# Reordering of the second-phase step across the tensor, scalar, vector and pool engines

A Trainium2 kernel in raw Bass, reviewed for correctness before it was run.

## The reference

~~~python
import numpy as np
import jax
import jax.numpy as jnp
def _softmax(x, axis=-1):
    return jax.nn.softmax(x, axis=axis)
def _gelu(x):
    return jax.nn.gelu(x, approximate=True)
def _silu(x):
    return jax.nn.silu(x)
def _sigmoid(x):
    return jax.nn.sigmoid(x)
def _layernorm(x, axis=-1, eps=1e-05):
    m = jnp.mean(x, axis=axis, keepdims=True)
    v = jnp.var(x, axis=axis, keepdims=True)
    return (x - m) / jnp.sqrt(v + eps)
def _scatter_add(tgt, idx, src, axis=0):
    return tgt.at[idx].add(src)
def _segment_sum(src, seg, n):
    return jax.ops.segment_sum(src, seg, n)
kernel_name = 'mk_gps_d1_gnn_r8_305a37'
def setup_inputs(seed: int=0):
    np.random.seed(seed)
    _w = jnp.asarray
    def _rec_inputs():
        import jax
        import jax.numpy as jnp
        _gk = jax.random.key(seed)
        x = -0.0003713 + 1 * jax.random.normal(jax.random.fold_in(_gk, 1), (12500, 256), jnp.float32)
        src = jax.random.randint(jax.random.fold_in(_gk, 2), (200000,), 0, 12500, jnp.int32)
        dst = jnp.minimum((12500 * jax.random.uniform(jax.random.fold_in(_gk, 3), (200000,)) ** 2.0).astype(jnp.int32), 99999)
        _o = jnp.argsort(dst, stable=True)
        src = src[_o]
        dst = dst[_o]
        return (x, src, dst)
    x, src, dst = _rec_inputs()
    def _L0_gnn_setup():
        import jax, jax.numpy as jnp
        import numpy as np
        N, IN_CH, HEADS, OUT_CH, E = (6250, 256, 4, 64, 100000)
        key = jax.random.key(seed)
        k1, k2, k3, k4, k5 = jax.random.split(key, 5)
        x = jax.random.normal(k1, (N, IN_CH), dtype=jnp.float32)
        edge_index = jax.random.randint(k2, (2, E), 0, N, dtype=jnp.int64)
        bw = float(np.sqrt(6.0 / (IN_CH + HEADS * OUT_CH)))
        ba = float(np.sqrt(6.0 / (HEADS + OUT_CH)))
        weight = jax.random.uniform(k3, (IN_CH, HEADS * OUT_CH), jnp.float32, -bw, bw)
        attn_l = jax.random.uniform(k4, (HEADS, OUT_CH), jnp.float32, -ba, ba)
        attn_r = jax.random.uniform(k5, (HEADS, OUT_CH), jnp.float32, -ba, ba)
        return {'x': x, 'edge_index': edge_index, 'weight': weight, 'attn_l': attn_l, 'attn_r': attn_r}
    _L0_gnn_all = _L0_gnn_setup()
    _L0_gnn_in = {k: v for k, v in _L0_gnn_all.items() if k in ('weight', 'attn_l', 'attn_r')}
    del _L0_gnn_all
    def _L0_mix_setup():
        import jax, jax.numpy as jnp
        import numpy as np
        NHEAD = 8
        ATT_EPS = 1e-06
        LN_EPS = 1e-05
        def _layernorm(x, g, b):
            mu = jnp.mean(x, axis=-1, keepdims=True)
            var = jnp.mean(jnp.square(x - mu), axis=-1, keepdims=True)
            return (x - mu) * jax.lax.rsqrt(var + LN_EPS) * g + b
        key = jax.random.key(seed)
        ks = jax.random.split(key, 7)
        N, L, C = (4, 2048, 256)
        s = 1.0 / np.sqrt(C)
        return {'x': jax.random.normal(ks[0], (N, L, C), jnp.float32), 'Wq': jax.random.normal(ks[1], (C, C), jnp.float32) * s, 'Wk': jax.random.normal(ks[2], (C, C), jnp.float32) * s, 'Wv': jax.random.normal(ks[3], (C, C), jnp.float32) * s, 'Wm': jax.random.normal(ks[4], (C, C), jnp.float32) * s, 'W1': jax.random.normal(ks[5], (2 * C, 2 * C), jnp.float32) * (1.0 / np.sqrt(2 * C)), 'W2': jax.random.normal(ks[6], (2 * C, C), jnp.float32) * (1.0 / np.sqrt(2 * C)), 'g1': jnp.ones((C,), jnp.float32), 'b1': jnp.zeros((C,), jnp.float32), 'g2': jnp.ones((C,), jnp.float32), 'b2': jnp.zeros((C,), jnp.float32)}
    _L0_mix_all = _L0_mix_setup()
    _L0_mix_in = {k: v for k, v in _L0_mix_all.items() if k in ('Wq', 'Wk', 'Wv', 'Wm', 'W1', 'W2', 'g1', 'b1', 'g2', 'b2')}
    del _L0_mix_all
    def _L0_ffn_setup():
        import jax, jax.numpy as jnp
        import numpy as np
        B, A = (512, 8)
        IN, OUT = (256, 256)
        SH1, SH2 = (256, 128)
        EH1, EH2 = (128, 64)
        E, TOPK = (4, 2)
        def _shared_mlp(x, W1, b1, W2, b2, W3, b3):
            h = jax.nn.relu(x @ W1 + b1)
            h = jax.nn.relu(h @ W2 + b2)
            return h @ W3 + b3
        def _experts_mlp(x, eW1, eb1, eW2, eb2, eW3, eb3):
            h = jax.nn.relu(jnp.einsum('baf,efh->ebah', x, eW1) + eb1[:, None, None, :])
            h = jax.nn.relu(jnp.einsum('ebah,ehg->ebag', h, eW2) + eb2[:, None, None, :])
            o = jnp.einsum('ebag,ego->ebao', h, eW3) + eb3[:, None, None, :]
            return jnp.moveaxis(o, 0, -1)
        key = jax.random.key(seed)
        ks = jax.random.split(key, 16)
        s = 0.05
        return {'x': jax.random.normal(ks[0], (B, A, IN), jnp.float32), 'sW1': jax.random.normal(ks[1], (IN, SH1), jnp.float32) * s, 'sb1': jnp.zeros((SH1,), jnp.float32), 'sW2': jax.random.normal(ks[2], (SH1, SH2), jnp.float32) * s, 'sb2': jnp.zeros((SH2,), jnp.float32), 'sW3': jax.random.normal(ks[3], (SH2, OUT), jnp.float32) * s, 'sb3': jnp.zeros((OUT,), jnp.float32), 'eW1': jax.random.normal(ks[4], (E, IN, EH1), jnp.float32) * s, 'eb1': jnp.zeros((E, EH1), jnp.float32), 'eW2': jax.random.normal(ks[5], (E, EH1, EH2), jnp.float32) * s, 'eb2': jnp.zeros((E, EH2), jnp.float32), 'eW3': jax.random.normal(ks[6], (E, EH2, OUT), jnp.float32) * s, 'eb3': jnp.zeros((E, OUT), jnp.float32), 'gW': jax.random.normal(ks[7], (IN, E), jnp.float32) * s, 'gb': jnp.zeros((E,), jnp.float32)}
    _L0_ffn_all = _L0_ffn_setup()
    _L0_ffn_in = {k: v for k, v in _L0_ffn_all.items() if k in ('sW1', 'sb1', 'sW2', 'sb2', 'sW3', 'sb3', 'eW1', 'eb1', 'eW2', 'eb2', 'eW3', 'eb3', 'gW', 'gb')}
    del _L0_ffn_all
    return {'x': x, 'src': src, 'dst': dst, 'L0_gnn_weight': _L0_gnn_in['weight'], 'L0_gnn_attn_l': _L0_gnn_in['attn_l'], 'L0_gnn_attn_r': _L0_gnn_in['attn_r'], 'L0_mix_Wq': _L0_mix_in['Wq'], 'L0_mix_Wk': _L0_mix_in['Wk'], 'L0_mix_Wv': _L0_mix_in['Wv'], 'L0_mix_Wm': _L0_mix_in['Wm'], 'L0_mix_W1': _L0_mix_in['W1'], 'L0_mix_W2': _L0_mix_in['W2'], 'L0_mix_g1': _L0_mix_in['g1'], 'L0_mix_b1': _L0_mix_in['b1'], 'L0_mix_g2': _L0_mix_in['g2'], 'L0_mix_b2': _L0_mix_in['b2'], 'L0_ffn_sW1': _L0_ffn_in['sW1'], 'L0_ffn_sb1': _L0_ffn_in['sb1'], 'L0_ffn_sW2': _L0_ffn_in['sW2'], 'L0_ffn_sb2': _L0_ffn_in['sb2'], 'L0_ffn_sW3': _L0_ffn_in['sW3'], 'L0_ffn_sb3': _L0_ffn_in['sb3'], 'L0_ffn_eW1': _L0_ffn_in['eW1'], 'L0_ffn_eb1': _L0_ffn_in['eb1'], 'L0_ffn_eW2': _L0_ffn_in['eW2'], 'L0_ffn_eb2': _L0_ffn_in['eb2'], 'L0_ffn_eW3': _L0_ffn_in['eW3'], 'L0_ffn_eb3': _L0_ffn_in['eb3'], 'L0_ffn_gW': _L0_ffn_in['gW'], 'L0_ffn_gb': _L0_ffn_in['gb']}
def reference(x, src, dst, L0_gnn_weight, L0_gnn_attn_l, L0_gnn_attn_r, L0_mix_Wq, L0_mix_Wk, L0_mix_Wv, L0_mix_Wm, L0_mix_W1, L0_mix_W2, L0_mix_g1, L0_mix_b1, L0_mix_g2, L0_mix_b2, L0_ffn_sW1, L0_ffn_sb1, L0_ffn_sW2, L0_ffn_sb2, L0_ffn_sW3, L0_ffn_sb3, L0_ffn_eW1, L0_ffn_eb1, L0_ffn_eW2, L0_ffn_eb2, L0_ffn_eW3, L0_ffn_eb3, L0_ffn_gW, L0_ffn_gb):
    import jax
    import jax.numpy as jnp
    def _L0_gnn_ref(x, edge_index, weight, attn_l, attn_r):
        import jax, jax.numpy as jnp
        import numpy as np
        N, IN_CH, HEADS, OUT_CH, E = (6250, 256, 4, 64, 100000)
        heads, out_ch = attn_l.shape
        n = x.shape[0]
        xt = jnp.matmul(x, weight).reshape(-1, heads, out_ch)
        row, col = (edge_index[0], edge_index[1])
        alpha_l = jnp.einsum('ehd,hd->eh', xt[row], attn_l)
        alpha_r = jnp.einsum('ehd,hd->eh', xt[col], attn_r)
        alpha = jax.nn.softmax(jax.nn.leaky_relu(alpha_l + alpha_r, 0.01), axis=1)
        tmp = jnp.einsum('nh,nhd->nd', alpha[:n], xt[col[:n]])
        out = jnp.broadcast_to(tmp[:, None, :], (n, heads, out_ch))
        return out.reshape(n, heads * out_ch)
    def _L0_mix_ref(x, Wq, Wk, Wv, Wm, W1, W2, g1, b1, g2, b2):
        import jax, jax.numpy as jnp
        import numpy as np
        NHEAD = 8
        ATT_EPS = 1e-06
        LN_EPS = 1e-05
        def _layernorm(x, g, b):
            mu = jnp.mean(x, axis=-1, keepdims=True)
            var = jnp.mean(jnp.square(x - mu), axis=-1, keepdims=True)
            return (x - mu) * jax.lax.rsqrt(var + LN_EPS) * g + b
        N, L, C = x.shape
        H = NHEAD
        D = C // H
        q = (x @ Wq).reshape(N, L, H, D)
        k = (x @ Wk).reshape(N, L, H, D)
        v = (x @ Wv).reshape(N, L, H, D)
        Q = jax.nn.elu(q) + 1.0
        K = jax.nn.elu(k) + 1.0
        v = v / L
        KV = jnp.einsum('nshd,nshv->nhdv', K, v)
        Z = 1.0 / (jnp.einsum('nlhd,nhd->nlh', Q, K.sum(axis=1)) + ATT_EPS)
        msg = jnp.einsum('nlhd,nhdv,nlh->nlhv', Q, KV, Z) * L
        msg = msg.reshape(N, L, C) @ Wm
        msg = _layernorm(msg, g1, b1)
        h = jnp.concatenate([x, msg], axis=-1) @ W1
        h = jax.nn.relu(h) @ W2
        msg = _layernorm(h, g2, b2)
        return x + msg
    def _L0_ffn_ref(x, sW1, sb1, sW2, sb2, sW3, sb3, eW1, eb1, eW2, eb2, eW3, eb3, gW, gb):
        import jax, jax.numpy as jnp
        import numpy as np
        B, A = (512, 8)
        IN, OUT = (256, 256)
        SH1, SH2 = (256, 128)
        EH1, EH2 = (128, 64)
        E, TOPK = (4, 2)
        def _shared_mlp(x, W1, b1, W2, b2, W3, b3):
            h = jax.nn.relu(x @ W1 + b1)
            h = jax.nn.relu(h @ W2 + b2)
            return h @ W3 + b3
        def _experts_mlp(x, eW1, eb1, eW2, eb2, eW3, eb3):
            h = jax.nn.relu(jnp.einsum('baf,efh->ebah', x, eW1) + eb1[:, None, None, :])
            h = jax.nn.relu(jnp.einsum('ebah,ehg->ebag', h, eW2) + eb2[:, None, None, :])
            o = jnp.einsum('ebag,ego->ebao', h, eW3) + eb3[:, None, None, :]
            return jnp.moveaxis(o, 0, -1)
        all_out = _experts_mlp(x, eW1, eb1, eW2, eb2, eW3, eb3)
        shared = _shared_mlp(x, sW1, sb1, sW2, sb2, sW3, sb3)
        gates = jax.nn.softmax(x @ gW + gb, axis=-1)
        topv, topi = jax.lax.top_k(gates, TOPK)
        topw = jax.nn.softmax(topv, axis=-1)
        sel = jnp.take_along_axis(all_out, topi[:, :, None, :], axis=-1)
        gated = jnp.sum(sel * topw[:, :, None, :], axis=-1)
        return shared + gated
    edge_index = jnp.stack([src, dst])
    xn = _layernorm(x, axis=-1)
    x = x + _L0_gnn_ref(xn, edge_index, L0_gnn_weight, L0_gnn_attn_l, L0_gnn_attn_r) + _L0_mix_ref(xn[None], L0_mix_Wq, L0_mix_Wk, L0_mix_Wv, L0_mix_Wm, L0_mix_W1, L0_mix_W2, L0_mix_g1, L0_mix_b1, L0_mix_g2, L0_mix_b2)[0]
    x = x + _L0_ffn_ref(_layernorm(x, axis=-1)[None], L0_ffn_sW1, L0_ffn_sb1, L0_ffn_sW2, L0_ffn_sb2, L0_ffn_sW3, L0_ffn_sb3, L0_ffn_eW1, L0_ffn_eb1, L0_ffn_eW2, L0_ffn_eb2, L0_ffn_eW3, L0_ffn_eb3, L0_ffn_gW, L0_ffn_gb)[0]
    return x
_drawn_inputs = setup_inputs
def setup_inputs(seed=0):
    import zlib
    import numpy as np
    out = dict(_drawn_inputs(seed))
    spreads = {'L0_mix_g1': (1.0, 0.2),
     'L0_mix_b1': (0.0, 0.1),
     'L0_mix_g2': (1.0, 0.2),
     'L0_mix_b2': (0.0, 0.1),
     'L0_ffn_sb1': (0.0, 0.8),
     'L0_ffn_sb2': (0.0, 0.445),
     'L0_ffn_sb3': (0.0, 0.1),
     'L0_ffn_eb1': (0.0, 0.8),
     'L0_ffn_eb2': (0.0, 0.8),
     'L0_ffn_eb3': (0.0, 0.286),
     'L0_ffn_gb': (0.0, 0.8)}
    factors = {'L0_ffn_eW1': 3.066, 'L0_ffn_eW2': 2.679}
    for name, (base, spread) in spreads.items():
        noise = np.random.default_rng([zlib.crc32(name.encode()), seed]).standard_normal(out[name].shape)
        drawn = base * np.exp(spread * noise) if base else spread * noise
        out[name] = jnp.asarray(drawn.astype(out[name].dtype))
    for name, factor in factors.items():
        out[name] = (out[name] * factor).astype(out[name].dtype)
    return out
~~~

## The kernel before

This version passed the check below.

Parts that the change does not touch are left out, as marked.

~~~python
from contextlib import ExitStack
import concourse.bass as bass
from concourse import mybir
F32 = mybir.dt.float32
F32R = mybir.dt.float32r
I32 = mybir.dt.int32
ALU = mybir.AluOpType
ACT = mybir.ActivationFunctionType
AXX = mybir.AxisListType.X
N_NODES = 12500
C = 256
HEADS, HEAD_CH = 4, 64
MIX_HEADS, MIX_CH = 8, 32
EXPERTS, TOPK = 4, 2
LN_EPS, ATT_EPS = 1e-5, 1e-6
P = 128
R = 125
T = 4
GR = R * T
NG = N_NODES // GR
CK = C // P
BANK = 512
XT_W = C + HEADS
XA_W = XT_W + HEADS
KX_W = C + 2
W_AT, W_TOTAL = {}, 0
# ... lines 27 to 30 left out
def gps_layer(nc, A):
    ctx = ExitStack()
    with ctx:
        def sb(name, shape, dt=F32, stack=ctx):
            return stack.enter_context(nc.sbuf_tensor(name, shape, dt))
        sems = {}
        def sem(name):
            if name not in sems:
                sems[name] = ctx.enter_context(nc.semaphore("s_" + name))
# ... lines 40 to 43 left out
        table_xt = nc.dram_tensor("table_xt", [N_NODES, XT_W], F32)
        table_al = nc.dram_tensor("table_al", [N_NODES, HEADS], F32)
# ... lines 46 to 79 left out
        LX, LM, LY, LZ = (0, 4), 1, 2, 3
# ... lines 81 to 151 left out
        psum = ctx.enter_context(nc.psum_tensor("psum", [P, 8, BANK], F32))
        def colT(b, n=None):
            return psum[:, b, 0:GR] if n is None else psum[:, b:b + n, 0:GR]
        def rowt(b, j, w=C):
            return psum[0:R, b + j // 2, (j % 2) * C:(j % 2) * C + w]
        def rows4(b):
# ... lines 158 to 220 left out
        def _(sp):
            def load_x(v, par, prefix):
                sp.dma_start(xb[par][:], x_rows[v]).then_inc(sem(f"{prefix}{par}"), 16)
            load_x(0, 0, "x")
            for to, of in first_loads:
# ... lines 226 to 230 left out
            for to, of in later_loads:
                sp.dma_start(to, of, allow_slow_non_contiguous=True).then_inc(sem("w_later"), 16)
            def phase1(v, par):
                if not isinstance(v, int) or v + 3 < NG:
# ... lines 235 to 251 left out
            sp.dma_start(gb_bc[:], A["L0_ffn_gb"].partition_broadcast(R)).then_inc(sem("gw"), 16)
            def phase2(i, par, a=True, c=True, more=True):
                if a and more:
                    need(sp, "gath", 128 * (i + 1))
# ... lines 256 to 270 left out
        def _(pe):
# ... lines 272 to 284 left out
            def p1_k(v, par):
# ... lines 286 to 291 left out
                last.then_inc(sem("k_mm"), 1)
            def p1_table(v, par, pair):
                need(pe, "xts", 2 * v + pair)
                for j in (2 * pair, 2 * pair + 1):
# ... lines 296 to 299 left out
                last.then_inc(sem("xt_mm"), 1)
            def p1_kx(v, par, pair, first=False, last=False):
                if pair == 0:
                    need(pe, "k_split", v + 1)
# ... lines 304 to 310 left out
                if pair == 1:
                    end.then_inc(sem("kx"), 1)
            def phase1(v, par, kx=True, more=True):
                p1_k(v, par)
                if more:
# ... lines 316 to 367 left out
            def w1_part(half, o, b, x):
# ... lines 369 to 372 left out
                return last
            def w2_pair(i, pair, c):
                if pair == 0:
                    need(pe, "h_lo", 2 * i)
                if c:
                    need(pe, *(("s1_relu", 2 * (i - 1)), ("e1_relu", 4 * (i - 2) + 1))[pair])
                for j in (2 * pair, 2 * pair + 1):
                    for k in range(4):
                        last = split_mm(pe, rowt(0, j), (tile(h_hi, k, j), tile(h_lo, k, j)),
                                        (wslice(w_hi, "W2", k), wslice(w_lo, "W2", k)), k == 0, k == 3)
                last.then_inc(sem("w2"), 1)
            def phase2(i, par, a=True, b=True, c=True, started=False):
                xT, mT, zT = (xT_hi, xT_lo), (mT_hi, mT_lo), (z_hi, z_lo)
# ... lines 386 to 396 left out
                if c:
                    if not b:
                        need(pe, "y", i - 1)
                    transposes(row_z, 0, "zt", "z_norm", T * (i - 2))
                if b:
                    for o in range(2, 4):
                        w1_part(1, o, 4 + o, mT).then_inc(sem("h_mm"), 1)
                if a and not started:
                    need(pe, "out", i - 2)
                    p2_transpose_x(i)
                if c:
                    need(pe, "zT", i - 1)
                    if b:
                        need(pe, "h_relu", 4 * (i - 1) + 2)
                    else:
                        need(pe, "e2g", i - 2)
                    hidden("sW1", 0, 0, 5, zT).then_inc(sem("s1_mm"), 1)
                    hidden("sW1", 0, 1, 0, zT).then_inc(sem("s1_mm"), 1)
                if a and not started:
                    if b:
                        need(pe, "h_relu", 4 * (i - 1) + 4)
                    p2_q(i)
                if c:
                    if not a:
                        need(pe, "out", i - 2)
                    for e in range(EXPERTS):
                        hidden("eW1", 2 * e, 0, 1 + e, zT).then_inc(sem("e1_mm"), 1)
                if a:
                    need(pe, "q", i + 1)
                    for j in range(T):
                        for q in range(CK):
                            last = pe.matmul(psum[0:R, 6, j * MIX_HEADS:(j + 1) * MIX_HEADS], tile(qf, q, j),
                                             ksum_h[:, q, :], start=q == 0, stop=q == CK - 1)
                    last.then_inc(sem("den"), 1)
                for pair in range(2):
                    if b:
                        w2_pair(i, pair, c)
                    if pair == 0:
                        if c:
                            need(pe, "gate_rows", i - 1)
                        if a:
                            need(pe, "den_rows", i + 1)
                        elif b:
                            need(pe, "h_relu", 4 * (i - 1) + 4)
                        for j in range(T):
                            last = pe.transpose(psum[:, 7, j * R:(j + 1) * R], scale_rows[:, j, :], ident[0:R, 0:R])
                        last.then_inc(sem("scale_t"), 1)
                    if a and pair == 1:
                        need(pe, "scaleT", i + 1)
                        for q in range(CK):
                            last = pe.matmul(colT(6 + q), den_sel[:, q, :], scaleT[:], start=True, stop=True)
                        last.then_inc(sem("dx"), 1)
                if c:
                    need(pe, "s1_lo", i - 1)
                    need(pe, "e1_relu", 4 * (i - 1))
                    hidden("sW2", 0, 0, 4, (s1_hi, s1_lo)).then_inc(sem("s2_mm"), 1)
                    for q in range(2):
                        need(pe, "e1_lo", 2 * (i - 2) + q + 1)
                        for m in range(2):
                            e = 2 * q + m
                            last = split_mm(pe, colT(2 + q), (wslice(w_hi, "eW2", e), wslice(w_lo, "eW2", e)),
                                            (e1_hi[:, e, :], e1_lo[:, e, :]), m == 0, m == 1)
                        last.then_inc(sem("e2_mm"), 1)
                    need(pe, "scaleT", i + 1)
                    need(pe, "s2_relu", i - 1)
                    for q in range(2):
                        last = pe.matmul(colT(4 + q), gate_sel[:, q, :], scaleT[:], start=True, stop=True)
                    last.then_inc(sem("gb"), 1)
                if a:
                    if not c:
                        if b:
                            need(pe, "h_relu", 4 * (i - 1) + 2)
                        hidden_of_xn()
                    need(pe, "qz", i + 1)
                    for j in range(T):
                        for q in range(CK):
                            last = split_mm(pe, rowt(6, j), (tile(z_hi, q, j), tile(z_lo, q, j)),
                                            (g_hi[:, q, :], g_lo[:, q, :]), q == 0, q == CK - 1)
                        if j % 2:
                            last.then_inc(sem("m_mm"), 1)
                    if c:
                        need(pe, "e2g", i - 1)
                        hidden_of_xn()
                if c:
                    need(pe, "s2_lo", i - 1)
                    need(pe, "e2_relu", 2 * (i - 1))
                    for j in range(T):
                        out = rowt(2, j)
                        pe.matmul(out, scaleT[:, j * R:(j + 1) * R], out_bias[:], start=True, stop=False)
                        split_mm(pe, out, (s2_hi[:, j * R:(j + 1) * R], s2_lo[:, j * R:(j + 1) * R]),
                                 (wslice(w_hi, "sW3", 0), wslice(w_lo, "sW3", 0)), False, False)
# ... lines 488 to 493 left out
            need(pe, "g_split", 1)
            phase2(0, 0, b=False, c=False, started=True)
            phase2(1, 1, c=False)
            phase2(2, 0)
# ... lines 498 to 501 left out
        def _(act):
# ... lines 503 to 506 left out
            def p1_norm(v, par):
                need(act, "rs_x1", v + 1)
                need(act, "x1t", v - 1)
                need(act, "x_split", v - 1)
                normalize(xn1[par], lambda j: xb[par][:, j, :], LX[par], "xn1")
            def p1_copyT(v, par):
                need(act, "x1t", v + 1)
                need(act, "xt_mm", 2 * (v - 1))
                act.activation(x1T_hi[par][:], colT(0, 2), ACT.Copy).then_inc(sem("x1T_hi"), 1)
            def phase1(v, par, more=2):
                need(act, "k_mm", v + 1)
                need(act, "k_split", v)
                act.activation(kf[:], rows4(2), ACT.Exp).then_inc(sem("k_exp"), 1)
                if more >= 1:
                    p1_copyT(v + 1, 1 - par)
# ... lines 522 to 536 left out
            for v in range(NG - 3, NG):
                phase1(v, v % 2, more=NG - 1 - v)
                if v == NG - 2:
                    need(act, "w2_mean", 1)
# ... lines 541 to 549 left out
            def p2_norm_x(i, par):
                need(act, "rs_x", i + 1)
                normalize(row_n, lambda j: xb[par][:, j, :], LX[par], "x_norm")
            def p2_copy_xT(i):
                need(act, "xt2", i + 1)
                act.activation(xT_hi[:], colT(2, 2), ACT.Copy).then_inc(sem("xT_hi"), 1)
            p2_norm_x(0, 0)
            p2_copy_xT(0)
            need(act, "kxt_mm", 1)
            act.activation(kxT[:], psum[:, 4:6, 0:C], ACT.Copy).then_inc(sem("kxT"), 1)
            need(act, "p1_pe", 1)
            act.activation(g_hi[:], psum[:, 5, :].rearrange("p (q n) -> p q n", q=CK), ACT.Copy).then_inc(sem("g_hi"), 1)
            act.drain().then_inc(sem("p1_act"), 1)
            def relu_split(out, hi, b, bias, count, mm, done):
                need(act, mm, count)
                act.activation(out, colT(b), ACT.Relu, bias=bias)
                act.activation(hi, colT(b), ACT.Relu, bias=bias).then_inc(sem(done), 1)
            def soft_exp(i, a, c):
                need(act, "soft_sub", i + 1)
                part = soft[:, 0 if c else 1:2 if a else 1, :, :]
                act.activation(part, part, ACT.Exp).then_inc(sem("soft_exp"), 1)
            def phase2(i, par, a=True, b=True, c=True, started=False):
                if b:
                    need(act, "mt", i)
                    act.activation(mT_hi[:], colT(0, 2), ACT.Copy).then_inc(sem("mT_hi"), 1)
                if c:
                    need(act, "rs_z", i - 1)
                    need(act, "zt", i - 2)
                    normalize(row_z, lambda j: xmid[par][:, j, :], LZ, "z_norm")
                if a and not started:
                    if b:
                        need(act, "mt", i)
                    p2_norm_x(i, par)
                if b:
                    need(act, "e2_lo", i - 2)
                for o in range(2):
                    if b:
                        relu_split(relu[0][:, o, :], h_hi[:, o, :], 4 + o, h_bias[:, o:o + 1],
                                   4 * (i - 1) + o + 1, "h_mm", "h_relu")
                    if c and o == 0:
                        need(act, "zt", i - 1)
                        act.activation(z_hi[:], colT(0, 2), ACT.Copy).then_inc(sem("z_hi"), 1)
                if b:
                    need(act, "e1_lo", 2 * (i - 2))
                    for o in range(2, 4):
                        relu_split(relu[1][:, o - 2, :], h_hi[:, o, :], 4 + o, h_bias[:, o:o + 1],
                                   4 * (i - 1) + o + 1, "h_mm", "h_relu")
                if a and not started:
                    p2_copy_xT(i)
                if c:
                    need(act, "s2_lo", i - 2)
                    for o in range(2):
                        relu_split(relu[2][:, o, :], s1_hi[:, o, :], 5 if o == 0 else 0, s1_bias[:, o:o + 1],
                                   2 * (i - 2) + o + 1, "s1_mm", "s1_relu")
                if a:
                    need(act, "q_mm", i + 1)
                    need(act, "qz", i)
                    act.activation(qf[:], colT(6, 2), ACT.Exp).then_inc(sem("q_exp"), 1)
                if c:
                    for e in range(EXPERTS):
                        if e == 0:
                            need(act, *(("h_lo", 2 * (i - 1) + 1) if b else ("e2_lo", i - 2)))
                        if e == 2:
                            need(act, *(("h_lo", 2 * (i - 1) + 2) if b else ("e1_lo", 2 * (i - 2))))
                        relu_split(relu[e // 2][:, e % 2, :], e1_hi[:, e, :], 1 + e, e1_bias[:, e:e + 1],
                                   4 * (i - 2) + e + 1, "e1_mm", "e1_relu")
                        if e == 2:
                            soft_exp(i, a, c)
                        if e == 3:
                            need(act, "gates", i - 1)
                            act.activation(top_e[:], soft[:, 0, :, :], ACT.Exp).then_inc(sem("top_exp"), 1)
                need(act, "scale_t", i + 1)
                act.activation(scaleT[:], colT(7), ACT.Copy).then_inc(sem("scaleT"), 1)
                if a:
                    need(act, "q_den", i + 1)
                    act.activation(z_hi[:], qf[:], ACT.Copy).then_inc(sem("qz_hi"), 1)
                if a and not c:
                    soft_exp(i, a, c)
                if c:
                    need(act, "s1_lo", i - 1)
                    relu_split(relu[2][:, 0, :], s2_hi[:], 4, s2_bias[:, 0:1], i - 1, "s2_mm", "s2_relu")
                    need(act, "e1_lo", 2 * (i - 2) + 1)
                    for q in range(2):
                        need(act, "e2_mm", 2 * (i - 2) + q + 1)
                        act.activation(relu[0][:, q, :], colT(2 + q), ACT.Relu,
                                       bias=e2_bias[:, q:q + 1]).then_inc(sem("e2_relu"), 1)
                    need(act, "e2g", i - 1)
                    act.activation(h_hi[:, 0:2, :], relu[0][:], ACT.Copy).then_inc(sem("e2_hi"), 1)
                if a:
                    need(act, "rs_m", i + 1)
                    need(act, "xt2", i + 1)
                    normalize(row_n, lambda j: rowt(6, j), LM, "m_norm")
            enter_phase2(act)
            phase2(0, 0, b=False, c=False, started=True)
            phase2(1, 1, c=False)
            phase2(2, 0)
# ... lines 646 to 649 left out
        def _(dve):
            tt, ts, stt = dve.tensor_tensor, dve.tensor_scalar, dve.scalar_tensor_tensor
            def stats(which, tiles, src):
                for j in tiles:
                    dve.bn_stats(bn[which % 4][:, j, :], src(j))
            def aggregate(which, done):
                dve.drain()
                for j in range(T):
                    last = dve.bn_aggr(mv[which][:, j, :], bn[which % 4][:, j, :])
                last.then_inc(sem(done), 1)
            def p1_stats(v, par):
                dve.drain()
                need(dve, f"x{par}", dma16(v, par))
                need(dve, "rs_x1", v - 1)
                stats(LX[par], range(T), lambda j: xb[par][:, j, :])
                aggregate(LX[par], "mv_x1")
            p1_stats(0, 0)
            need(dve, "w_first", 16 * len(first_loads))
            dve.tensor_copy(wk_hi[:], wk_raw[:])
            for s in range(2):
                tt(attn_prod[:, s, :, :], wx_raw[:, :, 0:C],
                   attn_bc[:, s, :].unsqueeze(1).broadcast_to([P, CK, C]), ALU.mult)
            dve.drain()
            tt(wk_lo[:], wk_raw[:], wk_hi[:], ALU.subtract)
# ... lines 674 to 681 left out
            def p1_lowT(v, par):
                need(dve, "x1T_hi", v + 1)
                tt(x1T_lo[par][:], colT(0, 2), x1T_hi[par][:], ALU.subtract).then_inc(sem("x1T"), 1)
            def phase1(v, par, more=2):
                if more >= 2:
                    p1_stats(v + 2, par)
# ... lines 688 to 696 left out
                dve.drain()
                stt(kf[:], rows4(2), 1.0, kf[:], ALU.add, ALU.max).then_inc(sem("kf"), 1)
                dve.drain()
                dve.tensor_copy(k_hi[par][:], kf[:]).then_inc(sem("k_hi"), 1)
# ... lines 701 to 705 left out
            def small_constants():
# ... lines 707 to 726 left out
                dve.drain()
                ts(w2_nmean[:], w2_nmean[:], -1.0 / C, None, ALU.mult).then_inc(sem("w2_mean"), 1)
                tt(out_bias[64:64 + EXPERTS + 1, :], ob_raw[64:64 + EXPERTS + 1, :], ob_hi[64:64 + EXPERTS + 1, :],
                   ALU.subtract)
            def second_parts(n):
# ... lines 732 to 738 left out
                if n == 2:
                    for c in range(CK):
                        stt(wslice(w_lo, "W1", 2 + c), wslice(w_raw, "W1", 2 + c), g1_col[:, c:c + 1],
                            wslice(w_hi, "W1", 2 + c), ALU.mult, ALU.subtract)
            def x_stats(v, par):
                need(dve, f"y{par}", dma16(v, par))
                need(dve, "rs_x", v - 1)
                stats(LX[par], range(T), lambda j: xb[par][:, j, :])
                aggregate(LX[par], "mv_x")
            def p2_lowT(i):
                need(dve, "xT_hi", i + 1)
                tt(xT_lo[:], colT(2, 2), xT_hi[:], ALU.subtract).then_inc(sem("xT"), 1)
            for v in range(NG - 3, NG):
                if v == NG - 1:
# ... lines 753 to 759 left out
            need(dve, "kx", NG)
            dve.tensor_copy(kx[:], psum[:, 6:8, 0:KX_W]).then_inc(sem("kxs"), 1)
            p2_lowT(0)
            need(dve, "hb_mm", 1)
# ... lines 764 to 776 left out
            dve.drain().then_inc(sem("p1_dve"), 1)
            def expert_logits(tiles):
                for j in tiles:
                    for e in range(EXPERTS):
# ... lines 781 to 801 left out
            def soft_chain_out(i, a, c):
# ... lines 803 to 809 left out
                if c:
                    last.then_inc(sem("gates"), 1)
                dve.drain()
            def compare(i):
# ... lines 814 to 819 left out
                tt(cm, cm, beats[:].rearrange("p e n j -> p (e n j)").unsqueeze(1).broadcast_to(
                    [R, T, 2 * EXPERTS * EXPERTS]), ALU.mult)
                dve.drain()
                dve.reduce_sum(rank[:], cmpb[:].rearrange("p t e n j -> p t e (n j)"), AXX)
            def top_weights(i):
                dve.drain()
                need(dve, "top_exp", i - 1)
                need(dve, "scale_t", i)
                stt(top_e[:], rank[:], float(TOPK), top_e[:], ALU.is_lt, ALU.mult)
                dve.drain()
                dve.reduce_sum(top_s[:], top_e[:], AXX)
                dve.drain()
                dve.reciprocal(top_s[:], top_s[:])
                dve.drain()
                tt(top_e[:], top_e[:], top_s[:].unsqueeze(2).broadcast_to([R, T, EXPERTS]), ALU.mult)
                dve.drain()
                dve.tensor_copy(top_hi[:], top_e[:])
                dve.drain()
                for at in (0, 64):
                    dve.tensor_copy(scale_rows[:, :, at:at + EXPERTS], top_hi[:])
                tt(scale_rows[:, :, 32:32 + EXPERTS], top_e[:], top_hi[:], ALU.subtract).then_inc(sem("gate_rows"), 1)
            def one_over_den(i):
                need(dve, "den", i + 1)
                ts(rden[:], psum[0:R, 6, 0:T * MIX_HEADS].rearrange("p (j h) -> p j h", j=T), ATT_EPS, None, ALU.add)
                dve.drain()
                dve.reciprocal(rden[:], rden[:])
                dve.drain()
                dve.tensor_copy(rden_hi[:], rden[:])
                dve.drain()
                dve.tensor_copy(scale_rows[:, :, 8:8 + MIX_HEADS], rden_hi[:])
                tt(scale_rows[:, :, 40:40 + MIX_HEADS], rden[:], rden_hi[:], ALU.subtract).then_inc(sem("den_rows"), 1)
            def graph_layer(v, par):
                dve.drain()
                need(dve, "base", v)
                for h in range(HEADS):
                    for j in range(T):
                        part = xg[par][:, j, h * HEAD_CH:(h + 1) * HEAD_CH]
                        al = soft[:, 1, j, h:h + 1]
                        if h == 0:
                            last = ts(gnn[:, j, :], part, al, nm[LX[par]][:, j:j + 1], ALU.mult, ALU.add)
                        else:
                            last = stt(gnn[:, j, :], part, al, gnn[:, j, :], ALU.mult, ALU.add)
                    if h == HEADS - 1:
                        last.then_inc(sem("gnn"), 1)
                    dve.drain()
            def phase2(i, par, a=True, b=True, c=True, more=True, started=False):
                if b:
                    need(dve, "mT_hi", i)
                    tt(mT_lo[:], colT(0, 2), mT_hi[:], ALU.subtract).then_inc(sem("mT"), 1)
                if b:
                    graph_layer(i - 1, 1 - par)
                if c:
                    need(dve, "z_hi", i - 1)
                    tt(z_lo[:], colT(0, 2), z_hi[:], ALU.subtract).then_inc(sem("zT"), 1)
                if b:
                    for j in range(T):
                        last = stt(base[:, j, :], xb[1 - par][:, j, :], rs1[1 - par][:, j:j + 1], b2_bc[:],
                                   ALU.mult, ALU.add)
                    last.then_inc(sem("t"), 1)
                if a and not started:
                    p2_lowT(i)
                if c:
                    expert_logits((0, 1, 2))
                if a:
                    need(dve, "q_exp", i + 1)
                    ts(qf[:], qf[:], 1.0, None, ALU.min)
                    dve.drain()
                    stt(qf[:], colT(6, 2), 1.0, qf[:], ALU.add, ALU.max).then_inc(sem("q"), 1)
                if c:
                    expert_logits((3,))
                    soft_chain_in(i, par, a, c)
                    soft_chain_out(i, a, c)
                    compare(i)
                    top_weights(i)
                if a:
                    one_over_den(i)
                if a and more:
                    x_stats(i + 1, 1 - par)
                if b:
                    need(dve, "w2", 2 * i - 1)
                    need(dve, "rs_y", i - 1)
                    stats(LY, (0, 1), lambda j: rowt(0, j))
                if a:
                    need(dve, "dx", i + 1)
                    tt(qf[:], qf[:], colT(6, 2), ALU.mult).then_inc(sem("q_den"), 1)
                if a and not c:
                    dve.drain()
                    soft_chain_in(i, par, a, c)
                    soft_chain_out(i, a, c)
                if b:
                    need(dve, "w2", 2 * i)
                    stats(LY, (2, 3), lambda j: rowt(0, j))
                    aggregate(LY, "mv_y")
                if a:
                    need(dve, "qz_hi", i + 1)
                    tt(z_lo[:], qf[:], z_hi[:], ALU.subtract).then_inc(sem("qz"), 1)
                if c:
                    need(dve, "e2_relu", 2 * (i - 1))
                    need(dve, "gb", i - 1)
                    tt(relu[0][:], relu[0][:], colT(4, 2), ALU.mult).then_inc(sem("e2g"), 1)
                if b:
                    need(dve, "rs_y", i)
                    need(dve, f"st{1 - par}", dma16(i - 3, 1 - par))
                    for j in range(T):
                        last = stt(xmid[1 - par][:, j, :], rowt(0, j), rs[LY][:, j:j + 1], g2_bc[:],
                                   ALU.mult, ALU.mult)
                    last.then_inc(sem("y"), 1)
                if c:
                    need(dve, "e2_hi", i - 1)
                    tt(h_lo[:, 0:2, :], relu[0][:], h_hi[:, 0:2, :], ALU.subtract).then_inc(sem("e2_lo"), 1)
                if a:
                    need(dve, "rs_m", i)
                    for pair in range(2):
                        need(dve, "m_mm", 2 * i + pair + 1)
                        stats(LM, (2 * pair, 2 * pair + 1), lambda j: rowt(6, j))
                    aggregate(LM, "mv_m")
                if b:
                    dve.drain()
                    need(dve, "base", i)
                    tt(xmid[1 - par][:], xmid[1 - par][:], base[:], ALU.add).then_inc(sem("xmid"), 1)
                    dve.drain()
                    need(dve, "rs_z", i - 1)
                    stats(LZ, range(T), lambda j: xmid[1 - par][:, j, :])
                    aggregate(LZ, "mv_z")
                if c:
                    need(dve, "out_mm", i - 1)
                    tt(xmid[par][:], xmid[par][:], rows4(2), ALU.add).then_inc(sem("out"), 1)
            enter_phase2(dve)
            need(dve, "gw", 32)
            need(dve, "masks", 1)
            phase2(0, 0, b=False, c=False, started=True)
            phase2(1, 1, c=False)
            phase2(2, 0)
            steps(dve, phase2, 3, NG - 1)
            phase2(NG - 1, (NG - 1) % 2, more=False)
            phase2(NG, NG % 2, a=False)
            phase2(NG + 1, (NG + 1) % 2, a=False, b=False)
        @block.gpsimd
        def _(pool):
            ptt, pts = pool.tensor_tensor, pool.tensor_scalar
            def rstd(which, mvs, count, done, plus_one=None):
                need(pool, mvs, count)
                ptt(veps[which][:], mv[which][:, :, 1], eps[:], ALU.add)
                pts(nmean[which][:], mv[which][:, :, 0], -1.0, None, ALU.mult)
                pool.drain()
                ptt(rs[which][:], veps[which][:], neg_half[:], ALU.pow)
                pool.drain()
                if plus_one is not None:
                    pts(plus_one[:], rs[which][:], 1.0, None, ALU.add)
                ptt(nm[which][:], nmean[which][:], rs[which][:], ALU.mult).then_inc(sem(done), 1)
            pool.memset(ident[:], 0.0)
            pool.memset(neg_half[:], -0.5)
            pool.memset(eps[:], LN_EPS)
            pool.drain()
            pool.affine_select(out=ident[:], in_=ident[:], compare_op=ALU.not_equal, fill=1.0, base=0,
                               pattern=[[-1, P]], channel_multiplier=1).then_inc(sem("ident"), 1)
            rstd(LX[0], "mv_x1", 1, "rs_x1")
            pool.memset(ew2_raw, 0.0)
# ... lines 978 to 983 left out
            def p1_rstd(v, par):
                need(pool, "xn1", T * (v - 1))
                rstd(LX[par], "mv_x1", v + 1, "rs_x1")
            def phase1(v, par, more=True):
                if more:
                    p1_rstd(v + 2, par)
                need(pool, "xr_hi", v + 1)
# ... lines 991 to 996 left out
            pool.memset(beats[:], 1.0)
            pool.memset(scale_rows[:], 0.0)
            pool.drain()
            for at in (0, 64):
                pool.memset(scale_rows[:, :, at + EXPERTS:at + EXPERTS + 1], 1.0)
            for n, sign in ((0, 1), (1, -1)):
                last = pool.affine_select(out=beats[:, :, n, :], in_=beats[:, :, n, :], compare_op=ALU.is_gt, fill=0.0,
                                          base=0, pattern=[[sign, EXPERTS], [-sign, EXPERTS]], channel_multiplier=0)
            last.then_inc(sem("masks"), 1)
            phase1(1, 1)
            steps(pool, phase1, 2, NG - 3)
            def rs_of_x(v, par):
                need(pool, f"idx{par}", 2 * dma16(v, par))
                need(pool, "t", v - 1)
                need(pool, "gnn", v - 1)
                rstd(LX[par], "mv_x", v + 1, "rs_x", plus_one=rs1[par])
            for v in range(NG - 3, NG):
                if v == NG - 1:
                    need(pool, "xn1", T * NG)
                    rs_of_x(0, 0)
                phase1(v, v % 2, more=v + 2 < NG)
            pool.drain().then_inc(sem("p1_pool"), 1)
            def gathers(par):
                for j in range(T):
                    pool.indirect_dma_start(xg[par][:, j, :], None, table_xt.ap(), bass.IndirectOffsetOnAxis(
                        idx[par][:, 1, j:j + 1], 0)).then_inc(sem("gath"), 16)
                    pool.indirect_dma_start(ag[par][:, j, :], None, table_al.ap(), bass.IndirectOffsetOnAxis(
                        idx[par][:, 0, j:j + 1], 0)).then_inc(sem("gath"), 16)
            def low(out, src, hi, done):
                ptt(out, src, hi, ALU.subtract).then_inc(sem(done), 1)
            def phase2(i, par, a=True, b=True, c=True, more=True):
                if a:
                    gathers(par)
                if b:
                    for n in range(2):
                        need(pool, "h_relu", 4 * (i - 1) + 2 * n + 2)
                        low(h_lo[:, 2 * n:2 * n + 2, :], relu[n][:], h_hi[:, 2 * n:2 * n + 2, :], "h_lo")
                if c:
                    need(pool, "s1_relu", 2 * (i - 1))
                    low(s1_lo[:], relu[2][:], s1_hi[:], "s1_lo")
                if b:
                    need(pool, "t", i)
                    need(pool, "gnn", i)
                    bv = base[:].rearrange("p j (h d) -> p j h d", h=HEADS)
                    ptt(bv, bv, gnn[:].unsqueeze(2).broadcast_to([R, T, HEADS, HEAD_CH]),
                        ALU.add).then_inc(sem("base"), 1)
                if c:
                    for n in range(2):
                        need(pool, "e1_relu", 4 * (i - 2) + 2 * n + 2)
                        low(e1_lo[:, 2 * n:2 * n + 2, :], relu[n][:], e1_hi[:, 2 * n:2 * n + 2, :], "e1_lo")
                if a and more:
                    rs_of_x(i + 1, 1 - par)
                if b:
                    need(pool, "y", i - 1)
                    rstd(LY, "mv_y", i, "rs_y")
                if c:
                    need(pool, "s2_relu", i - 1)
                    low(s2_lo[:], relu[2][:, 0, :], s2_hi[:], "s2_lo")
                if a:
                    need(pool, "m_norm", T * i)
                    rstd(LM, "mv_m", i + 1, "rs_m")
                if b:
                    need(pool, "z_norm", T * (i - 1))
                    rstd(LZ, "mv_z", i, "rs_z")
            enter_phase2(pool)
            phase2(0, 0, b=False, c=False)
            phase2(1, 1, c=False)
            phase2(2, 0)
            steps(pool, phase2, 3, NG - 1)
            phase2(NG - 1, (NG - 1) % 2, more=False)
            phase2(NG, NG % 2, a=False)
            phase2(NG + 1, (NG + 1) % 2, a=False, b=False)
_INS = ["x", "src", "dst", "L0_gnn_weight", "L0_gnn_attn_l", "L0_gnn_attn_r", "L0_mix_Wq", "L0_mix_Wk", "L0_mix_Wv",
        "L0_mix_Wm", "L0_mix_W1", "L0_mix_W2", "L0_mix_g1", "L0_mix_b1", "L0_mix_g2", "L0_mix_b2", "L0_ffn_sW1",
        "L0_ffn_sb1", "L0_ffn_sW2", "L0_ffn_sb2", "L0_ffn_sW3", "L0_ffn_sb3", "L0_ffn_eW1", "L0_ffn_eb1",
        "L0_ffn_eW2", "L0_ffn_eb2", "L0_ffn_eW3", "L0_ffn_eb3", "L0_ffn_gW", "L0_ffn_gb"]
def kernel(**inputs):
    import numpy as np
    import concourse.bacc as bacc
# ... lines 1076 to 1078 left out
    for name in _INS:
        a = np.ascontiguousarray(inputs[name])
        arrays[f"in_{name}"] = a
        aps[name] = nc.dram_tensor(f"in_{name}", a.shape, mybir.dt.from_np(a.dtype), kind="ExternalInput").ap()
    aps["out"] = nc.dram_tensor("out_0", (N_NODES, C), F32, kind="ExternalOutput").ap()
# ... lines 1084 to 1087 left out
~~~

## The change

The change reschedules the software-pipelined phase 2 without touching its arithmetic. PE runs both W2 pairs back to back and fills the wait for `scaleT` with the shared expert's second layer. ACT copies the transposed x between the last two hidden ReLUs. DVE reaches the router softmax and the W2 statistics sooner by postponing the residual base and the next tile's statistics, and Pool serves `e1_lo` and `rs_y` before the base addition.

~~~diff
--- before.py
+++ after.py
@@ -427,30 +427,30 @@
                         for q in range(CK):
                             last = pe.matmul(psum[0:R, 6, j * MIX_HEADS:(j + 1) * MIX_HEADS], tile(qf, q, j),
                                              ksum_h[:, q, :], start=q == 0, stop=q == CK - 1)
                     last.then_inc(sem("den"), 1)
-                for pair in range(2):
-                    if b:
+                if b:
+                    for pair in range(2):
                         w2_pair(i, pair, c)
-                    if pair == 0:
-                        if c:
-                            need(pe, "gate_rows", i - 1)
-                        if a:
-                            need(pe, "den_rows", i + 1)
-                        elif b:
-                            need(pe, "h_relu", 4 * (i - 1) + 4)
-                        for j in range(T):
-                            last = pe.transpose(psum[:, 7, j * R:(j + 1) * R], scale_rows[:, j, :], ident[0:R, 0:R])
-                        last.then_inc(sem("scale_t"), 1)
-                    if a and pair == 1:
-                        need(pe, "scaleT", i + 1)
-                        for q in range(CK):
-                            last = pe.matmul(colT(6 + q), den_sel[:, q, :], scaleT[:], start=True, stop=True)
-                        last.then_inc(sem("dx"), 1)
+                if c:
+                    need(pe, "gate_rows", i - 1)
+                if a:
+                    need(pe, "den_rows", i + 1)
+                elif b:
+                    need(pe, "h_relu", 4 * (i - 1) + 4)
+                for j in range(T):
+                    last = pe.transpose(psum[:, 7, j * R:(j + 1) * R], scale_rows[:, j, :], ident[0:R, 0:R])
+                last.then_inc(sem("scale_t"), 1)
                 if c:
                     need(pe, "s1_lo", i - 1)
                     need(pe, "e1_relu", 4 * (i - 1))
                     hidden("sW2", 0, 0, 4, (s1_hi, s1_lo)).then_inc(sem("s2_mm"), 1)
+                if a:
+                    need(pe, "scaleT", i + 1)
+                    for q in range(CK):
+                        last = pe.matmul(colT(6 + q), den_sel[:, q, :], scaleT[:], start=True, stop=True)
+                    last.then_inc(sem("dx"), 1)
+                if c:
                     for q in range(2):
                         need(pe, "e1_lo", 2 * (i - 2) + q + 1)
                         for m in range(2):
                             e = 2 * q + m
@@ -593,9 +593,11 @@
                     need(act, "e1_lo", 2 * (i - 2))
                     for o in range(2, 4):
                         relu_split(relu[1][:, o - 2, :], h_hi[:, o, :], 4 + o, h_bias[:, o:o + 1],
                                    4 * (i - 1) + o + 1, "h_mm", "h_relu")
-                if a and not started:
+                        if o == 2 and a:
+                            p2_copy_xT(i)
+                elif a and not started:
                     p2_copy_xT(i)
                 if c:
                     need(act, "s2_lo", i - 2)
                     for o in range(2):
@@ -614,11 +616,10 @@
                         relu_split(relu[e // 2][:, e % 2, :], e1_hi[:, e, :], 1 + e, e1_bias[:, e:e + 1],
                                    4 * (i - 2) + e + 1, "e1_mm", "e1_relu")
                         if e == 2:
                             soft_exp(i, a, c)
-                        if e == 3:
-                            need(act, "gates", i - 1)
-                            act.activation(top_e[:], soft[:, 0, :, :], ACT.Exp).then_inc(sem("top_exp"), 1)
+                    need(act, "gates", i - 1)
+                    act.activation(top_e[:], soft[:, 0, :, :], ACT.Exp).then_inc(sem("top_exp"), 1)
                 need(act, "scale_t", i + 1)
                 act.activation(scaleT[:], colT(7), ACT.Copy).then_inc(sem("scaleT"), 1)
                 if a:
                     need(act, "q_den", i + 1)
@@ -870,47 +871,47 @@
                     graph_layer(i - 1, 1 - par)
                 if c:
                     need(dve, "z_hi", i - 1)
                     tt(z_lo[:], colT(0, 2), z_hi[:], ALU.subtract).then_inc(sem("zT"), 1)
+                if c:
+                    expert_logits((0,))
+                if a and not started:
+                    p2_lowT(i)
+                if c:
+                    expert_logits((1, 2, 3))
+                if a:
+                    need(dve, "q_exp", i + 1)
+                    ts(qf[:], qf[:], 1.0, None, ALU.min)
+                    dve.drain()
+                    stt(qf[:], colT(6, 2), 1.0, qf[:], ALU.add, ALU.max).then_inc(sem("q"), 1)
+                if c:
+                    soft_chain_in(i, par, a, c)
+                    soft_chain_out(i, a, c)
+                    compare(i)
+                    top_weights(i)
+                if a:
+                    one_over_den(i)
                 if b:
                     for j in range(T):
                         last = stt(base[:, j, :], xb[1 - par][:, j, :], rs1[1 - par][:, j:j + 1], b2_bc[:],
                                    ALU.mult, ALU.add)
                     last.then_inc(sem("t"), 1)
-                if a and not started:
-                    p2_lowT(i)
-                if c:
-                    expert_logits((0, 1, 2))
-                if a:
-                    need(dve, "q_exp", i + 1)
-                    ts(qf[:], qf[:], 1.0, None, ALU.min)
-                    dve.drain()
-                    stt(qf[:], colT(6, 2), 1.0, qf[:], ALU.add, ALU.max).then_inc(sem("q"), 1)
-                if c:
-                    expert_logits((3,))
-                    soft_chain_in(i, par, a, c)
-                    soft_chain_out(i, a, c)
-                    compare(i)
-                    top_weights(i)
-                if a:
-                    one_over_den(i)
-                if a and more:
-                    x_stats(i + 1, 1 - par)
                 if b:
                     need(dve, "w2", 2 * i - 1)
                     need(dve, "rs_y", i - 1)
                     stats(LY, (0, 1), lambda j: rowt(0, j))
+                    need(dve, "w2", 2 * i)
+                    stats(LY, (2, 3), lambda j: rowt(0, j))
+                    aggregate(LY, "mv_y")
                 if a:
                     need(dve, "dx", i + 1)
                     tt(qf[:], qf[:], colT(6, 2), ALU.mult).then_inc(sem("q_den"), 1)
                 if a and not c:
                     dve.drain()
                     soft_chain_in(i, par, a, c)
                     soft_chain_out(i, a, c)
-                if b:
-                    need(dve, "w2", 2 * i)
-                    stats(LY, (2, 3), lambda j: rowt(0, j))
-                    aggregate(LY, "mv_y")
+                if a and more:
+                    x_stats(i + 1, 1 - par)
                 if a:
                     need(dve, "qz_hi", i + 1)
                     tt(z_lo[:], qf[:], z_hi[:], ALU.subtract).then_inc(sem("qz"), 1)
                 if c:
@@ -1033,23 +1034,23 @@
                         low(h_lo[:, 2 * n:2 * n + 2, :], relu[n][:], h_hi[:, 2 * n:2 * n + 2, :], "h_lo")
                 if c:
                     need(pool, "s1_relu", 2 * (i - 1))
                     low(s1_lo[:], relu[2][:], s1_hi[:], "s1_lo")
+                if c:
+                    for n in range(2):
+                        need(pool, "e1_relu", 4 * (i - 2) + 2 * n + 2)
+                        low(e1_lo[:, 2 * n:2 * n + 2, :], relu[n][:], e1_hi[:, 2 * n:2 * n + 2, :], "e1_lo")
+                if b:
+                    need(pool, "y", i - 1)
+                    rstd(LY, "mv_y", i, "rs_y")
                 if b:
                     need(pool, "t", i)
                     need(pool, "gnn", i)
                     bv = base[:].rearrange("p j (h d) -> p j h d", h=HEADS)
                     ptt(bv, bv, gnn[:].unsqueeze(2).broadcast_to([R, T, HEADS, HEAD_CH]),
                         ALU.add).then_inc(sem("base"), 1)
-                if c:
-                    for n in range(2):
-                        need(pool, "e1_relu", 4 * (i - 2) + 2 * n + 2)
-                        low(e1_lo[:, 2 * n:2 * n + 2, :], relu[n][:], e1_hi[:, 2 * n:2 * n + 2, :], "e1_lo")
                 if a and more:
                     rs_of_x(i + 1, 1 - par)
-                if b:
-                    need(pool, "y", i - 1)
-                    rstd(LY, "mv_y", i, "rs_y")
                 if c:
                     need(pool, "s2_relu", i - 1)
                     low(s2_lo[:], relu[2][:, 0, :], s2_hi[:], "s2_lo")
                 if a:
~~~

## The check

The check is the build for the chip, then a run in the instruction-level simulator with its race detector on. The run must end, and the outputs must be finite and agree with the reference within bounds. The ways it can end:

A. it passes
B. a data race: two accesses to the same memory (SBUF, PSUM or DRAM) that nothing orders, a PSUM bank conflict among them
C. a semaphore race: a wait that different increments can meet, or an increment or clear that is not ordered with a wait and can change what the wait sees
D. deadlock or hang: instructions wait on each other for ever, whether the build finds the cycle, the simulator stops, or the run times out
E. NaN or inf turns up in an output or on the way
F. wrong values: finite, but they differ from the reference by more than the check allows
G. a read of memory that was never written or still holds another tile's data, or an access out of bounds
H. the build refuses the kernel: no space, an operand or instruction that the hardware rules do not allow, or a check of the builder such as low-precision accumulation
I. the chip stops the program with an error

## The review, before the run

A step runs three tiles at once: a on tile i, b on i-1, c on i-2. Each formula survives unchanged, so the risk lies in wait cycles and in orderings that the old sequence implied.

**Delayed `t` (least trusted).** `base = xb*rs1 + b2` now follows `one_over_den`, so `xT`, `q`, `gate_rows` and `den_rows` no longer imply it.
- `base` and `rs1`: Pool waits explicitly, with `need(pool, "t", i)` before the addition and `need(pool, "t", v - 1)` with v = i+1 before `rs1[1-par]` is rewritten.
- `xb[1-par]`: the next x load overwrites it. The SP wait is in an omitted part. `t` is the natural semaphore, but this cannot be confirmed from the text.
- `base` against its last use: DVE itself read it late in step i-1, after waiting on Pool's `base`.

**Delayed `x_stats(i+1)`.** It still follows `t`. Pool's chain is `mv_y`, `rs_y`, `base`, `rs_of_x`, `s2_lo`. DVE gives `t` and then `mv_y` before it blocks on the next x, so even an x load gated on `base` would close no cycle. In this step the `s2_lo` that Pool then gives is needed only by the final output matmuls, and no DVE wait between `mv_y` and `x_stats` depends on it. `rs_x` still protects `mv[LX]`.

**Pool order.** `rs_y` waits for `mv_y`, hence both W2 pairs, which need `h_lo`, `s1_relu` and the first `e1_relu`. `h_lo` comes earlier on Pool; the other two come from ACT without help from this step's `base`. DVE's `graph_layer(i-1)` needs only `base` = i-1, from the previous step. No cycle.

**ACT move.** `p2_copy_xT` needs `xt2` = i+1. PE issues both `h_mm` for o=2,3 before `p2_transpose_x`, and PE's wait for `h_relu` 4(i-1)+4 comes later, before `p2_q`. The o=3 ReLU behind the copy therefore cannot block it. The visible call at tile 0 precedes any h ReLU, and the transpose writes banks 2 and 3, so a hidden wait on o=3 is unlikely. PE's reads of the previous `xT_hi`/`xT_lo` precede `xt2` in program order. The only `started` step has b false, so no copy is doubled. Moving `top_exp` out of the e==3 branch gives the same sequence.

**PSUM banks, steady step.**
- 0 and 1: `w2_pair` still waits for `s1_relu` 2(i-1) and `e1_relu` 4(i-2)+1. Statistics on bank 0 overlap PE on bank 1 only.
- 7: the scale transpose follows `q`, or `h_relu` when a is false. `dx` overwrites it after `scaleT`.
- 6: `one_over_den` has read it before `den_rows`, which PE awaits before the transpose, so `dx` is safe.
- 4: sW2 waits for all `e1_relu`, 4(i-1), and does not use `scaleT`. `gb` waits for `s2_relu`.
- 2 and 3: eW2 follows every `e1_relu`; the output waits for `e2_relu`.

**DVE hazards.** `q_den` now lacks the LY drain before `z_lo` reads `qf`. `x_stats` supplies one, and on the step with `more=False` the wait `need(dve, "qz_hi", i + 1)` closes it: ACT raises that only after `q_den` and its own read of `qf`. `expert_logits((0,))` follows the `z_hi` wait, which implies `z_norm`. The logits cannot use `base` or `gnn` as scratch, since the old order already had both live there. `bn` slots 0 to 3 stay distinct, and each aggregation starts with a drain.

**Edge steps.** At i=0 PE does den, scale, `dx`. At i=1 it does W2, scale, `dx`, then the x half of W1. At i=NG the branch `elif b` guards bank 7. At i=NG+1 only the c parts remain, as before. Increments per step are unchanged: `w2` 2, `scale_t` 1, `dx` 1, `t` 1, `rs_y` 1, `h_relu` 4. Waits use the same totals.

**Gathers.** Pool still passes the `idx` wait in `rs_of_x` before the next gathers, and its later wait for `mv_m`, which DVE raises after its own `gath` wait, keeps the `gath` counts ordered. Shapes, dtypes, allocations and numerics are untouched.

Chances: A 0.88, B 0.04, C 0.01, D 0.04, E 0.005, F 0.01, G 0.005, H 0.005, I 0.005.

Forecast: A.

## The result

The version passed the check.

## Which parts matter

Each of these was run through the same check:

- the change without its part at lines 431 to 453 (from `for pair in range(2):`) of the kernel before: passed the check
- the change without its part at lines 597 to 620 (from `if a and not started:`) of the kernel before: passed the check
- the change without its part at lines 874 to 882 (from `if b:`) of the kernel before: failed with a data race ("RaceCondition: Single-core race (core 0) / READ(xb0) without proper synchronization with prior op WRITE(xb0) that updates s_y0 to 32, but this READ only waited on s_y0 >= 16. The prior op is SDMA packets on HWDGE queue of SP (qSPDynamicHW) engines 0,1,2,3,4 (#117 on engine 0). / Prior Instruction I-187 :  SP DMACopy wait:S[s_t]>=1 out=[dt.float32@xb0_set:[[1024, 125], [1, 1024]]] in=[dt.float32@in_x_set+256000:[[1024, 125], [1, 1024]]] queue=qSPDynamicHW mode=Copy oob_is_err=True cce_op=AluOpType.bypass single_packet=False ant_dge_precooked=True  update:")

## Why

**The x buffer and `t`.** The move delays the residual base, `stt(base[:, j, :], xb[1 - par][:, j, :], ...)`, and its `then_inc(sem("t"), 1)`. The run with one part left out prints what the review could not see. The SP copy into `xb0` carries `wait:S[s_t]>=1`, and its source offset 256000 is 2 × 500 × 256, so it loads tile 2. In the step with i=1, `base` reads `xb[0]`, and the increment on its last instruction is what that copy waits for. Moving read and increment together keeps that order.

Lines 874 to 882 of the kernel before are the old base loop with its `t`, `p2_lowT` and `expert_logits((0, 1, 2))`. Restoring them alone, with the later copy still in place, would compute `base` twice a step. The first copy releases `xb0`, and the second still reads it. The message agrees: a read that waited on `s_y0 >= 16` against a write that raises it to 32. It does not name the reading instruction, so that reading of it is an inference. It shows that half of the move is unsafe, not that the old order was.

**`x_stats` after `t`.** On DVE the code order is the base loop, the W2 statistics, `q_den`, then `x_stats(i + 1, 1 - par)`. `x_stats` waits for the x load, and that load waits for `t`, as the message shows for tile 2. With `x_stats` first, the waiter would precede on the same engine the increment that releases it: a deadlock (not run).

**`base` on Pool.** The addition keeps `need(pool, "t", i)` and `need(pool, "gnn", i)`, and now follows `rs_y`. DVE issues `t` and `mv_y` before any wait of that step on this step's `base`; that wait, `need(dve, "base", i)`, comes near the end of its step. `graph_layer` needs only `base` i-1. A `base` wait ahead of `mv_y` on DVE would close a loop with Pool's new order (not run).

**PE order.** Both `w2_pair` calls now precede the scale transposes. They need `h_lo`, `s1_relu` and the first `e1_relu`, none of which needs the transposes of that step. sW2 writes bank 4 after `need(pe, "e1_relu", 4 * (i - 1))`, which covers the ReLU of expert 3 on that bank. `dx` overwrites banks 6 and 7 after `scaleT`; the `den_rows` wait ahead of the transposes already shows that DVE has read bank 6. With the old PE order and the rest of the change the check also passed, so the PE part is not needed for safety.

**ACT order.** The copy of xT now sits between the ReLUs for o=2 and o=3. PE issues both of those matmuls before `p2_transpose_x(i)`, and its wait for `h_relu` 4(i-1)+4 comes after, before `p2_q(i)`. The `elif a and not started` prevents a second copy; a plain `if` there would copy twice and raise `xT_hi` too often (not run). Without the ACT part the check passed too.

**`qf` on DVE.** The drain of the LY aggregation now stands before `q_den`. `need(dve, "qz_hi", i + 1)` still orders the `z_lo` read: ACT raises it only after waiting for `q_den`.

**Not settled.** The Pool reordering and the rest of the DVE reordering had no separate run. The remaining SP waits and the bodies of several helpers are not printed. Nothing shows whether the new order is faster.

## On a chip

The simulator pass says nothing about the speed of the new order on a chip; no time is shown. The Trainium skill's PSUM page says that two engines on one bank and quadrant at once raise an error and can give wrong data. Semaphore waits, those quoted above among them, are what keep them apart, and no chip run is shown.

## The review in hindsight

The forecast was right. The deciding step was the treatment of the delayed `t` and `x_stats`: "It still follows `t`", together with the explicit Pool waits on `t`, and the argument that DVE "gives `t` and then `mv_y` before it blocks on the next x".

The review called `t` "the natural semaphore" for the x load and said this could not be confirmed from the text. The message of the failing run confirms it for the load of tile 2 into `xb0`. Naming that place as the least trusted was also apt, since it is where the half-applied change broke.

The walks through the PE and ACT moves reached the right conclusion. The runs without those parts show further that neither is needed for correctness.

## What to carry to other kernels

When a block is moved within an engine's program, move the last read of a buffer and the increment that frees it together, and make sure no second copy of the read stays behind. A read left after the increment can race with the refill, which is the likeliest reading of the run with one part left out. Then list every wait between the old and the new place and check that none depends, directly or through another engine, on the moved increment.
